# A change to a kernel

A Trainium2 kernel in raw Bass. Each change is traced through the code before it is run; then its result is given, and at the end why.

## The inputs

From the reference program:

~~~python
kernel_name = 'mk_macaron_d1_jaxref_r4_7463c1'
~~~

The reference program's inputs, by name, type and shape:

~~~text
L0_attn_x: float32 [4, 1024, 256]
L0_attn_Wq: float32 [256, 256]
L0_attn_bq: float32 [256]
L0_attn_Wk: float32 [256, 256]
L0_attn_bk: float32 [256]
L0_attn_Wv: float32 [256, 256]
L0_attn_bv: float32 [256]
L0_attn_Wo: float32 [256, 256]
L0_attn_bo: float32 [256]
L0_attn_J_attn: float32 [16, 16, 16]
L0_attn_lambda_attn: float32 []
L0_ffn_Wg: float32 [256, 8]
L0_ffn_W_in: float32 [8, 256, 1024]
L0_ffn_W_out: float32 [8, 512, 256]
~~~

## The kernel

This version passes the check below. Parts that the changes do not touch are left out, as marked.

~~~python
from contextlib import ExitStack
import concourse.bass as bass
from concourse import mybir
F32 = mybir.dt.float32
F32R = mybir.dt.float32r
BF16 = mybir.dt.bfloat16
I32 = mybir.dt.int32
ALU = mybir.AluOpType
ACT = mybir.ActivationFunctionType
AX = mybir.AxisListType
P = 128
BATCH, SEQ, D = 4, 1024, 256
TOK = BATCH * SEQ
NT = TOK // P
KD = D // P
EXP, TOPK, FF = 8, 2, 512
CAP = 1280
ST = CAP // P
KF = FF // P
ROW = D + 1
NOWHERE = 1 << 20
LN_EPS = 1e-5
CHUNKS = [(0, 512), (512, 512), (1024, 256)]
class Kit:
# ... lines 25 to 32 left out
    def part(self, eng):
        eng.sem_inc(self.step_sem("parted"), 1)
    def sb(self, name, shape, dt=F32, ctx=None):
        return (ctx or self.ctx).enter_context(self.nc.sbuf_tensor(name, shape, dt))
    def ps(self, name, shape, ctx=None, dt=F32):
        return (ctx or self.ctx).enter_context(self.nc.psum_tensor(f"{name}_psum", shape, dt))
# ... lines 39 to 48 left out
    def sem(self, name):
        return self.ctx.enter_context(self.nc.semaphore(name))
# ... lines 51 to 58 left out
def constants(kit):
    nc = kit.nc
    c = {
        "ident": kit.sb("ident", [P, P]),
# ... lines 63 to 65 left out
        "mask": kit.sb("mask", [P, QC]),
# ... lines 67 to 70 left out
MASKED = -1e38
HEADS, HD = 16, 16
GH = 4
NG = HEADS // GH
HP = 32
PACK = 6 * HD
KT = SEQ // P
QC = 512
def build_constants(kit, c, x_dram):
# ... lines 80 to 82 left out
    with nc.Block() as block:
# ... lines 84 to 92 left out
        def _(pool):
            link = chain(kit, pool, "pool_step")
            for name, v in (("ident", 0.0), ("ident_bf", 0.0), ("before_bf", 1.0), ("ones_bf", 1.0),
                            ("mask", 0.0)):
                link(nc.gpsimd.memset(c[name][:], v))
            for name in ("ident", "ident_bf"):
# ... lines 99 to 102 left out
            link(nc.gpsimd.affine_select(out=c["mask"][:, QC - P:], in_=c["mask"][:, QC - P:], compare_op=ALU.is_ge,
                                         fill=MASKED, base=0, pattern=[[-1, P]], channel_multiplier=1))
# ... lines 105 to 123 left out
W_PARTS = [(z * NIN // 2, (z + 1) * NIN // 2) for z in range(2)] + [(NIN, NIN + NOUT)]
def expert_weights(kit, ctx, r):
    sb = lambda n, dt=F32: kit.sb(f"e{r}_{n}", [P, NIN + NOUT], dt, ctx)
    return {"raw": sb("w_raw"), "hi": [sb(f"w_hi{u}", F32R) for u in range(2)], "lo": [sb(f"w_lo{u}", F32R) for u in range(2)]}
def load_weights(eng, weights, w_in_dram, w_out_dram, e, sem):
    eng.dma_start(weights["raw"][:, 0:NIN].rearrange("p (k f) -> p k f", k=KD),
                  w_in_dram.rearrange("e (k p) f -> p (e k) f", p=P)[:, bass.ds(e * KD, KD), :]).then_inc(sem, 16)
    eng.dma_start(weights["raw"][:, NIN:].rearrange("p (k d) -> p k d", k=KF),
                  w_out_dram.rearrange("e (k p) d -> p (e k) d", p=P)[:, bass.ds(e * KF, KF), :]).then_inc(sem, 16)
def route(kit, c, r, wg_dram, w_in_dram, w_out_dram, disp, ydram, gates, weights):
    nc, x = kit.nc, c["x"]
    U = 4
    with ExitStack() as ctx:
        sb = lambda n, s, dt=F32: kit.sb(f"r{r}_{n}", s, dt, ctx)
        ps = lambda n, s: kit.ps(f"r{r}_{n}", s, ctx)
# ... lines 139 to 161 left out
        tp = [ps(f"tp{u}", [P, KD, P]) for u in range(2)]
        lg_ps = [ps(f"lg{u}", [P, 512]) for u in range(2)]
        within_ps = ps("within", [P, TOPK * NT * EXP])
        total_ps = ps("total", [P, TOPK * NT * EXP])
        (wg_in, blank_ready, filled, stats_done, root_ready, root_done, normed, row_kept,
         tposed, xnT_ready, logits_done, lg_free, centred, powered, hot_ready, counted,
         ids_ready, routed, ids_moved, w_loaded, w_split, w_rest) = kit.sems_again(
            "route", "wg_in blank_ready filled stats_done root_ready root_done normed row_kept "
            "tposed xnT_ready logits_done lg_free centred powered hot_ready counted "
            "ids_ready routed ids_moved w_loaded w_split w_rest")
        sent0, sent1 = kit.sems(f"r{r}_sent", "0 1")
        with nc.Block() as block:
            @block.sync
            def _(sp):
                sp.dma_start(wg[:], wg_dram.rearrange("(k p) e -> p k e", p=P)).then_inc(wg_in, 16)
                load_weights(nc.sync, weights, w_in_dram, w_out_dram, 0, w_loaded)
# ... lines 178 to 209 left out
            def _(dve):
# ... lines 211 to 218 left out
                dve.sem_inc(tposed, U)
                dve.sem_inc(row_kept, U)
# ... lines 221 to 282 left out
                nc.vector.tensor_tensor(weights["lo"][0][:], weights["raw"][:], weights["hi"][0][:].bitcast(F32),
                                        ALU.subtract).then_inc(w_rest, 1)
# ... lines 285 to 287 left out
            def _(act):
                act.wait_ge(root_ready, 1)
                nc.scalar.activation(rstd[:], tmp[2][:], ACT.Sqrt).then_inc(root_done, 1)
                act.sem_inc(logits_done, 2)
# ... lines 292 to 300 left out
                act.wait_ge(w_loaded, 32)
                nc.scalar.copy(weights["hi"][0][:], weights["raw"][:]).then_inc(w_split, 1)
            @block.tensor
            def _(pe):
                pe.wait_ge(wg_in, 16)
                pe.sem_inc(lg_free, 2)
                pe.sem_inc(xnT_ready, 2)
                def transposes(t, u):
                    pe.wait_ge(normed, t + 1)
                    pe.wait_ge(xnT_ready, t + 1)
                    for k in range(KD):
                        last = nc.tensor.transpose(tp[u % 2][:, k, :], stage[u][:, k * P:(k + 1) * P], c["ident"][:])
                    last.then_inc(tposed, 1)
                def project(t, u):
                    pe.wait_ge(xnT_ready, t + 3)
                    pe.wait_ge(lg_free, t + 1)
                    for k in range(KD):
                        last = nc.tensor.matmul(lg_ps[u % 2][:, 0:EXP], xnT[u % 2][:, k, :], wg[:, k, :],
                                                start=(k == 0), stop=(k == KD - 1))
                    last.then_inc(logits_done, 1)
                with nc.tensor.Fori(0, NT // U) as i:
                    for u in range(U):
                        transposes(i * U + u, u)
                        if u:
                            project(i * U + u - 1, u - 1)
                    project(i * U + U - 1, U - 1)
                pe.wait_ge(hot_ready, 1)
                nc.tensor.matmul(within_ps[:], c["before_bf"][:], hot_bf[:], start=True, stop=True)
                nc.tensor.matmul(total_ps[:], c["ones_bf"][:], hot_bf[:], start=True, stop=True).then_inc(counted, 1)
def experts(kit, c, r, w_in_dram, w_out_dram, disp, ydram, spare, weights):
    nc = kit.nc
    with ExitStack() as ctx:
        sb = lambda n, s, dt=F32: kit.sb(f"e{r}_{n}", s, dt, ctx)
        ps = lambda n, s: kit.ps(f"e{r}_{n}", s, ctx)
        w_raw, w_hi, w_lo = weights["raw"], weights["hi"], weights["lo"]
        slots = [sb(f"slots{u}", [P, ST * ROW]) for u in range(2)]
        s_hi, s_lo = sb("s_hi", [P, KD, CAP], F32R), sb("s_lo", [P, KD, CAP], F32R)
        act_a = [sb(f"act_a{u}", [P, 512]) for u in range(2)]
        hid = [sb(f"hid{u}", [P, 512]) for u in range(2)]
        h_hi = [sb(f"h_hi{u}", [P, KF, 512], F32R) for u in range(2)]
        h_lo = [sb(f"h_lo{u}", [P, KF, 512], F32R) for u in range(2)]
        res = [sb(f"res{u}", [P, D]) for u in range(4)]
        tp = ps("tp", [P, KD, 512])
        a_ps = [ps(f"a{u}", [P, 512]) for u in range(2)]
        g_ps = [ps(f"g{u}", [P, 512]) for u in range(2)]
        o_ps = [ps(f"o{u}", [P, 512]) for u in range(2)]
        (w_loaded, w_split, w_rest, s_tposed, s_hi_done, s_lo_done, a_done, g_done, gelu_done, hid_done,
         h_hi_done, h_lo_done, o_done, res_ready, slots_free) = kit.sems_again(
            "experts", "w_loaded w_split w_rest s_tposed s_hi_done s_lo_done a_done g_done gelu_done hid_done "
            "h_hi_done h_lo_done o_done res_ready slots_free")
        slots_in = kit.sems_again("experts_slots_in", "0 1")
        y_sent = kit.sems(f"e{r}_y_sent", "0 1 2 3")
        NC, NW = len(CHUNKS), len(W_PARTS)
        w_in_at = lambda w, k, f: w[:, k * 2 * FF + f * P:k * 2 * FF + (f + 1) * P]
        w_out_at = lambda w, k: w[:, NIN + k * D:NIN + (k + 1) * D]
        HID0, O0, RES0, Y0 = 2, 2 * ST, 2, 16
        RB = len(res)
        sent_in = lambda q, n: len([m for m in range(n) if m % RB == q])
        BODY = 2 * ST
        SENT = sent_in(0, BODY) * 16
        assert all(sent_in(q, BODY) * 16 == SENT for q in range(RB))
        m_ = lambda u, ci, f: (u * NC + ci) * KF + f
        def in_turn(eng, body):
            with eng.Fori(0, EXP // 2 - 1) as i:
                body(i, 0, True)
                body(i, 1, True)
            body(EXP // 2 - 1, 0, True)
            body(EXP // 2 - 1, 1, False)
        with nc.Block() as block:
            @block.sync
            def _(sp):
                sp.sem_inc(w_rest, NW)
                disp_v = disp.rearrange("(q j) c -> q (j c)", j=ST)
# ... lines 374 to 384 stand in the diff
                    load_next(i * 2 + 2, 0)
                    load_next(i * 2 + 3, 1)
            @block.gpsimd
            def _(pool):
                last_row = nc.gpsimd.to_reg(TOPK * TOK - 1)
                link = chain(kit, pool, "pool_step")
                for q in range(RB):
                    link(nc.gpsimd.memset(res[q][:], 0.0))
                for q in range(RB):
                    nc.gpsimd.dma_start(spare[q], res[q][:, 0:16]).then_inc(y_sent[q], Y0)
                def body(i, u, more):
                    e = i * 2 + u
                    def rests(ci):
                        n = CHUNKS[ci][1]
                        for f in range(KF):
                            m = e * NC * KF + ci * KF + f
                            pool.wait_ge(h_hi_done, m + 1)
                            hh = h_hi[(u * NC + ci) % 2][:, f, 0:n]
                            nc.gpsimd.tensor_tensor(h_lo[(u * NC + ci) % 2][:, f, 0:n], hid[m_(u, ci, f) % 2][:, 0:n],
                                                    hh.bitcast(F32), ALU.subtract).then_inc(h_lo_done, 1)
                    def send(ci):
                        c0, n = CHUNKS[ci]
                        for j in range(c0 // P, (c0 + n) // P):
                            pool.wait_ge(res_ready, e * ST + j + 1 + RES0)
                            kit.part(pool)
                            at = bass.IndirectOffsetOnAxis(
                                ap=slots[u][:, j * ROW + D:j * ROW + D + 1].bitcast(I32), axis=0)
                            nc.gpsimd.indirect_dma_start(ydram, at, res[(u * ST + j) % RB][:], None,
                                                         bounds_check=last_row,
                                                         oob_is_err=False).then_inc(y_sent[(u * ST + j) % RB], 16)
                    rests(0)
                    for q in range(RB):
                        pool.wait_ge(y_sent[q], Y0 + i * SENT + sent_in(q, u * ST) * 16)
                    pool.sem_inc(slots_free, 1)
                    rests(1)
                    send(0)
                    rests(2)
                    send(1)
                    send(2)
                in_turn(nc.gpsimd, body)
                for q in range(RB):
                    pool.wait_ge(y_sent[q], Y0 + EXP // 2 * SENT)
            @block.vector
            def _(dve):
                dve.sem_inc(o_done, O0)
                def slots_lo(e, ci):
                    c0, n = CHUNKS[ci]
                    dve.wait_ge(s_hi_done, e * NC + ci + 1)
                    nc.vector.tensor_tensor(s_lo[:, :, c0:c0 + n], tp[:, :, 0:n],
                                            s_hi[:, :, c0:c0 + n].bitcast(F32), ALU.subtract).then_inc(s_lo_done, 1)
                def body(i, u, more):
                    e = i * 2 + u
                    def hidden(ci):
                        n = CHUNKS[ci][1]
                        h = (u * NC + ci) % 2
                        c0 = CHUNKS[ci - 2][0] + CHUNKS[ci - 2][1] - (0 if ci >= 2 else CAP)
                        dve.wait_ge(o_done, e * ST + c0 // P + O0)
                        for f in range(KF):
                            m = e * NC * KF + ci * KF + f
                            q = m_(u, ci, f) % 2
                            dve.wait_ge(gelu_done, m + 1)
                            dve.wait_ge(g_done, m + 1)
                            dve.wait_ge(h_lo_done, m + 1)
                            nc.vector.tensor_tensor(hid[q][:, 0:n], act_a[q][:, 0:n], g_ps[q][:, 0:n],
                                                    ALU.mult).then_inc(hid_done, 1)
                            dve.wait_ge(hid_done, m + 1 + HID0)
                            nc.vector.tensor_copy(h_hi[h][:, f, 0:n], hid[q][:, 0:n]).then_inc(h_hi_done, 1)
                    def weights_rest(z):
                        a, b = W_PARTS[z]
                        dve.wait_ge(w_split, e * NW + z + 1)
                        nc.vector.tensor_tensor(w_lo[1 - u][:, a:b], w_raw[:, a:b], w_hi[1 - u][:, a:b].bitcast(F32),
                                                ALU.subtract).then_inc(w_rest, 1)
# ... lines 457 to 472 left out
            def _(act):
                act.sem_inc(hid_done, HID0)
                act.sem_inc(h_lo_done, HID0)
# ... lines 476 to 479 left out
                def body(i, u, more):
# ... lines 481 to 497 left out
                    def weights_high(z):
                        a, b = W_PARTS[z]
                        if z == 0:
                            act.wait_ge(w_loaded, (e + 1) * 32)
# ... lines 502 to 524 left out
            def _(pe):
                pe.sem_inc(s_lo_done, 1)
                pe.sem_inc(res_ready, RES0)
                def transposes(e, u, tile, ci):
# ... lines 529 to 532 left out
                    for j in range(n // P):
                        for k in range(KD):
                            at = (c0 // P + j) * ROW + k * P
                            last = nc.tensor.transpose(tp[:, k, j * P:(j + 1) * P], slots[u][:, at:at + P], c["ident"][:])
                    last.then_inc(s_tposed, 1)
                def body(i, u, more):
                    e = i * 2 + u
                    def up(ci):
                        c0, n = CHUNKS[ci]
                        pe.wait_ge(s_lo_done, e * NC + ci + 2)
                        if ci == 0:
                            pe.wait_ge(w_rest, (e + 1) * NW)
                        for f in range(KF):
# ... lines 546 to 548 left out
                            for half, bank, done in ((0, a_ps, a_done), (KF, g_ps, g_done)):
                                terms = [(w, s, k) for k in range(KD)
                                         for w, s in ((w_hi[u], s_hi), (w_hi[u], s_lo), (w_lo[u], s_hi))]
                                for z, (w, s, k) in enumerate(terms):
                                    last = nc.tensor.matmul(bank[q][:, 0:n], w_in_at(w, k, half + f),
                                                            s[:, k, c0:c0 + n], start=(z == 0),
                                                            stop=(z == len(terms) - 1))
                                last.then_inc(done, 1)
                    def down(ci):
# ... lines 558 to 560 left out
                        for j in range(n // P):
# ... lines 562 to 565 left out
                            for z, (w, s, k) in enumerate(terms):
                                last = nc.tensor.matmul(o_ps[(u * ST + c0 // P + j) % 2][:, 0:D],
                                                        s[:, k, j * P:(j + 1) * P], w_out_at(w, k),
                                                        start=(z == 0), stop=(z == len(terms) - 1))
                            last.then_inc(o_done, 1)
# ... lines 571 to 585 left out
def combine(kit, c, r, ydram, gates, out_dram):
    nc, x = kit.nc, c["x"]
    U = 4
    with ExitStack() as ctx:
        y = [kit.sb(f"c{r}_y{u}", [P, TOPK, U, D], F32, ctx) for u in range(2)]
        mixed, first, stored = kit.sems(f"c{r}", "mixed first stored")
        y_in = kit.sems(f"c{r}_y_in", "0 1")
        with nc.Block() as block:
            @block.sync
            def _(sp):
                yv = ydram.rearrange("(k t p) d -> p k t d", k=TOPK, p=P)
                sp.sem_inc(mixed, 2 * U)
# ... lines 598 to 604 left out
            def _(dve):
                with nc.vector.Fori(0, NT // U // 2) as i:
                    for u in range(2):
                        s = i * 2 + u
                        dve.wait_ge(y_in[u], (i + 1) * 16 * TOPK)
                        for k in range(TOPK):
                            if k:
                                dve.wait_ge(first, (s + 1) * U)
                            for v in range(U):
                                t = s * U + v
                                xt = x[:, bass.ds(t * D, D)]
                                nc.vector.scalar_tensor_tensor(
                                    xt, y[u][:, k, v, :], gates[:].rearrange("p k t -> p (k t)")[:, bass.ds(t + k * NT, 1)],
                                    xt, ALU.mult, ALU.add).then_inc(mixed if k else first, 1)
            if out_dram is not None:
# ... lines 620 to 627 left out
def project(kit, c, w, packs, v_dram):
    nc, x = kit.nc, c["x"]
    U = QC // P
    with ExitStack() as ctx:
        sb = lambda n, s, dt=F32: kit.sb(f"q_{n}", s, dt, ctx)
        ps = lambda n, s: kit.ps(f"q_{n}", s, ctx)
# ... lines 634 to 636 left out
        NW = 3 * KD * D
        w_raw = sb("w_raw", [P, NW + KD * P])
        w_hi, w_lo = (sb(n, [P, NW + KD * P], F32R) for n in ("w_hi", "w_lo"))
# ... lines 640 to 643 left out
        x_hi, x_lo = (sb(n, [P, KD, QC], F32R) for n in ("x_hi", "x_lo"))
        full = {n: [sb(f"{n}{u}", [P, QC]) for u in range(KD)] for n in ("q", "tq", "t", "k", "tk")}
        tq_hi, tq_lo = ([sb(f"{n}{u}", [P, QC], F32R) for u in range(KD)] for n in ("tq_hi", "tq_lo"))
        pack = [sb(f"pack{u}", [P, 8, QC], F32R) for u in range(KD)]
        vals = sb("vals", [P, U, HEADS, HP])
        tp = ps("tp", [P, KD, QC])
        y_ps = [ps(f"y{u}", [P, QC]) for u in range(2)]
        t_ps = [ps(f"t{u}", [P, QC]) for u in range(KD)]
        v_ps = [ps(f"v{u}", [P, QC]) for u in range(2)]
# ... lines 653 to 657 left out
        jt = lambda a, g: a[:, NW + g * P:NW + (g + 1) * P]
        N_W = 3 + 2 * KD + 2 + HEADS
        Q_HI, Q_LO, T_HI, T_LO, K_HI, K_LO, TK_HI, TK_LO = range(8)
        with nc.Block() as block:
            @block.sync
            def _(sp):
# ... lines 664 to 672 left out
                for h in range(HEADS):
                    r0 = h * HD % P
                    sp.dma_start(w_raw[r0:r0 + HD, NW + h * HD:NW + (h + 1) * HD], w["J"][h]).then_inc(w_in, 16)
                for sem, n in ((pool_lo, 6), (tq_rest, 2), (lo_done, 2), (t_read, 2), (full_done, 8), (chunk_out, 16), (v_out, 16)):
                    sp.sem_inc(sem, n)
                with nc.sync.Fori(0, BATCH) as b:
                    for half in range(2):
                        i = b * 2 + half
                        for g in range(KD):
                            sp.wait_ge(pool_lo, 6 + (i + 1) * 6 - (3 if g == 0 else 0))
                            kit.part(sp)
                            sp.wait_ge(lo_done, 2 + (i + 1) * 2 - (1 if g == 0 else 0))
                            sp.dma_start(packs.rearrange("a b (g p) c -> b g p a c", p=P)[bass.ds(b, 1), g, :, :, half * QC:(half + 1) * QC]
# ... lines 686 to 688 left out
                        for g in range(NG):
                            sp.dma_start(v_dram.rearrange("(b g) t p c -> b g t p c", g=NG)
                                         [bass.ds(b, 1), g, half * U:(half + 1) * U, :, :].rearrange("o t p c -> p (o t) c"),
                                         vals[:, :, g * GH:(g + 1) * GH, :].rearrange("p u h c -> p u (h c)")).then_inc(v_out, 16)
# ... lines 693 to 695 left out
            def _(pool):
                nc.gpsimd.memset(w_raw[:, NW:], 0.0).then_inc(j_zero, 1)
# ... lines 698 to 707 left out
            def _(dve):
# ... lines 709 to 721 left out
                dve.sem_inc(tposed, 1)
                with nc.vector.Fori(0, 2 * BATCH) as i:
# ... lines 724 to 731 left out
                    for g in range(KD):
# ... lines 733 to 742 left out
                        nc.vector.tensor_scalar(full["t"][g][:], t_ps[g][:], lam[:, 0:1], None, ALU.mult).then_inc(t_read, 1)
# ... lines 744 to 754 left out
            def _(act):
# ... lines 756 to 758 left out
                with nc.scalar.Fori(0, 2 * BATCH) as i:
                    act.wait_ge(tposed, i + 2)
                    nc.scalar.copy(x_hi[:], tp[:]).then_inc(x_hi_done, 1)
                    for g in range(KD):
                        for m in range(2):
# ... lines 764 to 768 left out
                            if m == 0:
                                nc.scalar.activation(full["q"][g][:], y_ps[n % 2][:], ACT.Identity, bias=bias[:, 2, g:g + 1],
                                                     scale=0.25).then_inc(full_done, 1)
                            else:
                                nc.scalar.activation(full["k"][g][:], y_ps[n % 2][:], ACT.Identity,
                                                     bias=bias[:, 1, g:g + 1]).then_inc(full_done, 1)
                            nc.scalar.activation(full[names[1]][g][:], y_ps[n % 2][:], ACT.Tanh,
                                                 bias=bias[:, m, g:g + 1]).then_inc(full_done, 1)
            @block.tensor
            def _(pe):
                pe.wait_ge(w_split, 1)
                pe.sem_inc(x_lo_done, 1)
                pe.sem_inc(v_read, 2)
                def split_product(out, terms, last_sem):
                    for z, (a, b) in enumerate(terms):
                        last = nc.tensor.matmul(out, a, b, start=(z == 0), stop=(z == len(terms) - 1))
                    last.then_inc(last_sem, 1)
                with nc.tensor.Fori(0, 2 * BATCH) as i:
                    pe.wait_ge(x_lo_done, i + 1)
                    for u in range(U):
                        pe.wait_ge(normed, i * U + u + 1)
                        for k in range(KD):
                            last = nc.tensor.transpose(tp[:, k, u * P:(u + 1) * P], stage[u][:, k * P:(k + 1) * P], c["ident"][:])
                    last.then_inc(tposed, 1)
                    pe.wait_ge(x_lo_done, i + 2)
                    def q_or_k(g, m):
                        n = g * 2 + m
                        if n >= 2:
                            pe.wait_ge(full_done, 8 + i * 8 + (n - 1) * 2)
                        else:
                            pe.wait_ge(full_done, 8 + i * 8)
                        split_product(y_ps[n % 2][:], [(wt(a, m, k, g * P, P), b[:, k, :]) for k in range(KD)
                                                       for a, b in ((w_hi, x_hi), (w_hi, x_lo), (w_lo, x_hi))], y_done)
                    def tangents(g):
                        pe.wait_ge(tq_rest, 2 + i * 2 + g + 1)
                        pe.wait_ge(t_read, i * 2 + 2)
                        split_product(t_ps[g][:], [(jt(w_hi, g), tq_hi[g][:]), (jt(w_hi, g), tq_lo[g][:]),
                                                   (jt(w_lo, g), tq_hi[g][:])], t_done)
                    def values(u):
                        pe.wait_ge(v_read, i * U + u + 1)
                        split_product(v_ps[u % 2][:, 0:D], [(a[:, k, u * P:(u + 1) * P], wt(b, 2, k, 0, D)) for k in range(KD)
                                                            for a, b in ((x_hi, w_hi), (x_lo, w_hi), (x_hi, w_lo))], v_done)
                    q_or_k(0, 0)
                    q_or_k(0, 1)
                    tangents(0)
                    q_or_k(1, 0)
                    q_or_k(1, 1)
                    tangents(1)
                    for u in range(U):
                        values(u)
def attend(kit, c, packs, v_dram, o_dram, bo_dram):
    nc, x = kit.nc, c["x"]
    GROUPS = BATCH * NG
    NB = 3
    def diagonal(k0):
        return [(k0, 0, 0, QC, 0), (k0 + 3, 7 * P, 3 * P, P, P), (k0 + 1, 4 * P, P, 3 * P, 0)], [(k0 + 2, 0, 2 * P, 2 * P, 0)]
    A0, B0 = diagonal(0)
    A1, B1 = diagonal(4)
    full_pair = lambda k0: [(k0, 0, 0, QC, 0), (k0 + 1, QC, 0, QC, 0)]
    STEPS = [(0, A0), (0, B0), (1, full_pair(0)), (1, full_pair(2)), (1, A1), (1, B1)]
    WIDTH = [1024, 256, 1024, 1024, 1024, 256]
    NS = len(STEPS)
    UNITS = [(qt, part) for qt in range(KT) for part in range(1 + (qt >= 4))]
    NU = len(UNITS)
    with ExitStack() as ctx:
        sb = lambda n, s, dt=F32: kit.sb(f"a_{n}", s, dt, ctx)
        ps = lambda n, s: kit.ps(f"a_{n}", s, ctx)
        qp = [sb(f"qp{u}", [PACK + 1, GH, SEQ], F32R) for u in range(NB)]
        kp = [sb(f"kp{u}", [PACK + 1, GH, SEQ], F32R) for u in range(NB)]
        vg = [sb(f"vg{u}", [P, KT, GH, HP]) for u in range(NB)]
        wts = [sb(f"wts{u}", [P, GH, 2 * QC]) for u in range(2)]
        parts = [sb(f"parts{u}", [P, KT, 2]) for u in range(2)]
# ... lines 841 to 852 stand in the diff
        loaded = kit.sems("a_loaded", "0 1 2")
        row_in = kit.sems("a_row_in", "0 1 2 3")
        stored = kit.sems("a_stored", "0 1")
        NL = 13
# ... lines 857 to 864 stand in the diff
                for u in range(NB):
                    body(i, u, False)
            body(GROUPS // NB, 0, True)
        with nc.Block() as block:
            @block.sync
            def _(sp):
                sp.dma_start(bo[:], bo_dram.partition_broadcast(P)).then_inc(bo_in, 16)
                def load(gi, u):
                    for block_row, (qa, ka) in enumerate(((0, 4), (0, 5), (1, 4), (2, 6), (2, 7), (3, 6))):
                        for t, a in ((qp, qa), (kp, ka)):
                            sp.dma_start(t[u][block_row * HD:(block_row + 1) * HD, :, :].bitcast(F32),
                                         packs[a].rearrange("b (g j r) c -> (b g) r j c", g=NG, j=GH)[bass.ds(gi, 1), :, :, :]
                                         .rearrange("o r j c -> (o r) j c")).then_inc(loaded[u], 16)
                    sp.dma_start(vg[u][:].rearrange("p t h c -> p t (h c)"),
                                 v_dram[bass.ds(gi, 1), :, :, :].rearrange("o t p c -> p (o t) c")).then_inc(loaded[u], 16)
                def rows(gi, u):
                    for h in range(GH):
                        sp.wait_ge(negated, gi * GH + h + 1)
                        sp.dma_start(qp[u][PACK:PACK + 1, h, :].bitcast(F32), neg[h % 2][:].bitcast(F32)).then_inc(row_in[h], 16)
                def store(g):
                    for ch in range(2):
                        sp.wait_ge(o_taken, 1 + g * 2 + ch + 1)
                        sp.dma_start(o_dram.rearrange("g p c -> (g p) c")[bass.ds(g * P, P), ch * QC:(ch + 1) * QC],
                                     o_sb[ch][:]).then_inc(stored[ch], 16)
                def next_groups(g, u, more):
                    rows(g + 1, (u + 1) % NB)
                    if more:
                        sp.wait_ge(mixed, MIX0 + (g + 1) * NS)
                        load(g + NB, u)
                    store(g)
                for g in range(NB):
                    load(g, g)
                for ch in range(2):
                    sp.sem_inc(stored[ch], OUT0)
                rows(0, 0)
                FULL = (GROUPS - NB) // NB
                with nc.sync.Fori(0, FULL) as i:
                    for u in range(NB):
                        next_groups(i * NB + u, u, True)
                for g in range(FULL * NB, GROUPS - 1):
                    next_groups(g, g % NB, g + NB < GROUPS)
                store(GROUPS - 1)
                for ch in range(2):
                    sp.wait_ge(stored[ch], OUT0 + GROUPS * 16)
            @block.gpsimd
            def _(pool):
                link = chain(kit, pool, "pool_step")
                for u in range(NB):
                    link(nc.gpsimd.memset(kp[u][PACK:PACK + 1, :, :].bitcast(F32), 1.0))
                for u in range(2):
                    link(nc.gpsimd.memset(parts[u][:], -3e38))
                pool.sem_inc(made, 1)
                pool.wait_ge(bo_in, 16)
                xv = x[:].rearrange("p (t d) -> p t d", d=D)
                nc.gpsimd.tensor_tensor(xv, xv, bo[:].unsqueeze(1).to_broadcast([P, NT, D]), ALU.add).then_inc(bo_added, 1)
                def body(i, u, last):
                    g = i * NB + u
                    for s in range(NS):
                        for z, (kt, col, q0, w, lead) in enumerate(on_diagonal(s)):
                            if z == 0:
                                pool.wait_ge(weighed, 2 + g * NS * GH + (s + 1) * GH)
                                kit.part(pool)
                            block_w = wts[(u * NS + s) % 2][:, :, col:col + P]
                            nc.gpsimd.affine_select(out=block_w, in_=block_w, compare_op=ALU.is_ge, fill=0.0, base=0,
                                                    pattern=[[0, GH], [1, P]], channel_multiplier=-1).then_inc(cleared, 1)
                groups(nc.gpsimd, body)
            @block.vector
# ... lines 932 to 952 stand in the diff
                def body(i, u, last):
                    g = i * NB + u
                    for s in range(NS):
# ... lines 956 to 975 stand in the diff
                    nc.scalar.copy(o_sb[ch][:], o_ps[:]).then_inc(o_taken, 1)
                def body(i, u, last):
                    g = i * NB + u
                    for s in range(NS):
                        for j in range(GH):
                            q = s * GH + j
                            act.wait_ge(scored, g * NS * GH + q + 1)
                            if j == 0:
                                act.wait_ge(mixed, g * NS + s + 1)
                            w = WIDTH[s]
                            nc.scalar.activation(wts[(u * NS + s) % 2][:, j, 0:w], s_ps[q % 2][:, 0:w], ACT.Exp).then_inc(weighed, 1)
# ... lines 987 to 1019 stand in the diff
                    if s == 0:
                        pe.wait_ge(row_in[j], (g + 1) * 16)
                    pe.wait_ge(weighed, g * NS * GH + q + 1)
                    for kt, col, q0, w, lead in blocks:
                        at = ch * QC + q0
                        last = nc.tensor.matmul(s_ps[q % 2][:, col - lead:col + w], kp[u][:, j, kt * P:(kt + 1) * P],
                                                qp[u][:, j, at - lead:at + w], start=True, stop=True)
                    last.then_inc(scored, 1)
                def mix(g, u, s, blocks, done):
                    ch = STEPS[s][0]
                    for kt, col, q0, w, lead in blocks:
                        if kt == 0:
                            pe.wait_ge(o_taken, 1 + g * 2 + ch)
                        if kt // 4 == ch:
                            pe.wait_ge(cleared, g * clears[NS] + clears[s + 1])
                        for j in range(GH):
                            pe.wait_ge(weighed, 2 + g * NS * GH + s * GH + j + 1)
                            last = nc.tensor.matmul(o_ps[j * HP:(j + 1) * HP, q0:q0 + w], vg[u][:, kt, j, :],
                                                    wts[(u * NS + s) % 2][:, j, col:col + w], start=(kt == 0),
                                                    stop=(kt == ch * 4 + 2), skip_group_check=True)
                    if done:
                        last.then_inc(mixed, 1)
                def body(i, u, last):
                    g = i * NB + u
                    if not last:
                        pe.wait_ge(loaded[(u + 1) % NB], (i + (u + 1) // NB + 1) * NL * 16)
                    for s in range(NS):
                        for j in range(GH):
# ... lines 1048 to 1055 stand in the diff
                                part = blocks[:cut] if j == 1 else blocks[cut:]
                                if len(blocks) == 1:
                                    part = blocks if j == 3 else []
# ... lines 1059 to 1073 stand in the diff
    U = QC // P
    with ExitStack() as ctx:
        wo = kit.sb("p_wo", [P, KD, D], F32, ctx)
        sums = kit.sb("p_sums", [P, QC], F32, ctx)
        o, inv, mean = ([kit.sb(f"p_{n}{u}", [P, KD, QC], F32, ctx) for u in range(2)] for n in ("o", "inv", "mean"))
        y_ps = [kit.ps(f"p_y{u}", [P, QC], ctx) for u in range(2)]
        wo_in, sums_in, inverted, inv_out, averaged, y_done, y_read = kit.sems(
            "p", "wo_in sums_in inverted inv_out averaged y_done y_read")
        o_in = kit.sems("p_o_in", "0 1")
        NL = KD * 2
        assert BATCH * HEADS * SEQ == P * QC
        with nc.Block() as block:
            @block.sync
            def _(sp):
                of_heads = o_dram.rearrange("g (j r) (a c) -> (g j) r a c", j=GH, a=2)
                sp.dma_start(sums[:], of_heads[:, HD, :, :]).then_inc(sums_in, 16)
                sp.dma_start(wo[:], wo_dram.rearrange("(k p) d -> p k d", p=P)).then_inc(wo_in, 16)
                sp.wait_ge(inverted, 1)
                sp.dma_start(inv_dram, sums[:]).then_inc(inv_out, 16)
                sp.wait_ge(inv_out, 16)
                sp.sem_inc(averaged, 2)
                inv_of = inv_dram.rearrange("(h a) c -> h a c", a=2)
                HK = P // HD
                with nc.sync.Fori(0, BATCH) as b:
                    for half in range(2):
                        sp.wait_ge(averaged, b * 2 + half + 1)
                        for k in range(KD):
                            heads = bass.ds(b * HEADS + k * HK, HK)
                            sp.dma_start(o[half][:, k, :], of_heads[heads, 0:HD, half, :]).then_inc(o_in[half], 16)
                            sp.dma_start(inv[half][:, k, :], inv_of[heads, half:half + 1, :]
                                         .to_broadcast([HK, HD, QC])).then_inc(o_in[half], 16)
            @block.vector
            def _(dve):
                dve.wait_ge(sums_in, 16)
                nc.vector.reciprocal(sums[:], sums[:]).then_inc(inverted, 1)
                dve.sem_inc(y_done, 2 * U)
                with nc.vector.Fori(0, BATCH) as b:
                    def average(half):
                        i = b * 2 + half
                        dve.wait_ge(o_in[half], (b + 1) * NL * 16)
                        dve.wait_ge(y_done, (i + 1) * U)
                        nc.vector.tensor_tensor(mean[half][:], o[half][:], inv[half][:], ALU.mult).then_inc(averaged, 1)
                    def add(half):
                        for u in range(U):
                            t = (b * 2 + half) * U + u
                            dve.wait_ge(y_done, 2 * U + t + 1)
                            xt = x[:, bass.ds(t * D, D)]
                            nc.vector.tensor_tensor(xt, y_ps[u % 2][:, 0:D], xt, ALU.add).then_inc(y_read, 1)
                    average(0)
                    average(1)
                    add(0)
                    add(1)
                dve.wait_ge(y_read, NT + 2)
            @block.tensor
            def _(pe):
                pe.wait_ge(wo_in, 16)
                pe.sem_inc(y_read, 2)
                with nc.tensor.Fori(0, BATCH) as b:
                    for half in range(2):
                        i = b * 2 + half
                        pe.wait_ge(averaged, i + 1 + 2)
                        for u in range(U):
                            t = i * U + u
                            pe.wait_ge(y_read, t + 1)
                            for k in range(KD):
                                last = nc.tensor.matmul(y_ps[u % 2][:, 0:D], mean[half][:, k, u * P:(u + 1) * P], wo[:, k, :],
                                                        start=(k == 0), stop=(k == KD - 1))
                            last.then_inc(y_done, 1)
def program(nc, x, w, out):
    with ExitStack() as ctx:
# ... lines 1144 to 1151 left out
        v_dram = scratch("values", (BATCH * NG, KT, P, GH * HP))
        o_dram = scratch("attended", (BATCH * NG, P, SEQ))
        inv_dram = scratch("inverse_sums", (P, QC))
        build_constants(kit, c, x)
        def mixture(r, to):
            with ExitStack() as both:
                weights = expert_weights(kit, both, r)
                route(kit, c, r, w["Wg"], w["W_in"], w["W_out"], disp[r], ydram, gates, weights)
                experts(kit, c, r, w["W_in"], w["W_out"], disp[r], ydram, spare, weights)
# ... lines 1161 to 1184 left out
~~~

## The check

Each version is built for the chip and then run in the instruction-level simulator with its race detector on. The run must end, and the outputs must be finite and agree with the reference within bounds. A version can fail by a data race, a semaphore race, a deadlock, NaN or inf, wrong values, a read of memory that it has not written, or a refusal by the build. The simulator fills memory that was never written with NaN and refuses most reads of bytes that still belong to an earlier tile.

## Change 1, to the kernel above

~~~diff
--- before.py
+++ after.py
@@ -374,11 +374,11 @@
                 def load_slots(e, u):
                     sp.dma_start(slots[u][:], disp_v[bass.ds(e * P, P), :]).then_inc(slots_in[u], 16)
                 def load_next(e, u, first=False):
+                    sp.wait_ge(w_rest, e * NW)
+                    load_weights(nc.sync, weights, w_in_dram, w_out_dram, e, w_loaded)
                     if not first:
                         sp.wait_ge(slots_free, e)
                     load_slots(e, u)
-                    sp.wait_ge(w_rest, e * NW)
-                    load_weights(nc.sync, weights, w_in_dram, w_out_dram, e, w_loaded)
                 load_slots(0, 0)
                 load_next(1, 1, first=True)
                 with nc.sync.Fori(0, EXP // 2 - 1) as i:
@@ -841,12 +841,12 @@
         tops = [sb(f"tops{u}", [P, KT]) for u in range(2)]
         neg = [sb(f"neg{u}", [KT, P], F32R) for u in range(2)]
         o_sb = [sb(f"o_sb{u}", [P, QC]) for u in range(2)]
-        masked = [sb(f"masked{u}", [P, QC], BF16) for u in range(2)]
+        masked = [sb(f"masked{u}", [P, QC], BF16) for u in range(3)]
         bo = sb("bo", [P, D])
         s_ps = [ps(f"s{u}", [P, 2 * QC]) for u in range(2)]
-        m_ps = [ps(f"m{u}", [P, QC]) for u in range(2)]
+        NM = 3
+        m_ps = [ps(f"m{u}", [P, QC]) for u in range(NM)]
         o_ps = ps("o", [P, QC])
-        t_ps = ps("t", [P, QC])
         (made, bo_in, scored, weighed, cleared, mixed, maxed, max_read, topped, turned, negated, o_taken,
          bo_added) = kit.sems(
             "a", "made bo_in scored weighed cleared mixed maxed max_read topped turned negated o_taken bo_added")
@@ -857,8 +857,17 @@
         MIX0, OUT0 = 2, 16
         on_diagonal = lambda s: [b for b in STEPS[s][1] if b[0] // 4 == STEPS[s][0]]
         clears = [sum(len(on_diagonal(z)) for z in range(s)) for s in range(NS + 1)]
-        m_b = lambda h, z: (h * NU + z) % 2
         TURNS = (8, 15, 20)
+        UNITS_AT = lambda q: [(q // 6, 2 * (q % 6) + d) for d in range(2)]
+        FIRST = [(h, z) for h in range(GH) for z in (*range(NU), None)]
+        ORDER = [e for q in range(NS * GH) for e in UNITS_AT(q) + ([(TURNS.index(q), None)] if q in TURNS else [])]
+        ORDER.append((GH - 1, None))
+        assert len(ORDER) % NM == 1 and FIRST[-NM:] == ORDER[-NM:]
+        def bank(ub, order, entry):
+            return (ub + order.index(entry)) % NM
+        def before(n, order, entry):
+            at = order.index(entry) - NM
+            return (n, order[at]) if at >= 0 else (n - 1, ORDER[at])
         def groups(eng, body):
             assert GROUPS % NB == 1
             with eng.Fori(0, GROUPS // NB) as i:
@@ -932,21 +941,21 @@
             def _(dve):
                 dve.wait_ge(made, 1)
                 dve.sem_inc(turned, 2)
-                def maxima(n, h, units):
-                    for z in units:
+                def maxima(n, ub, order, units):
+                    for h, z in units:
                         qt, part = UNITS[z]
                         m = n * GH * NU + h * NU + z
                         dve.wait_ge(maxed, m + 1)
                         width = (qt + 1) * P - part * QC if part or qt < 4 else QC
-                        top, seen = parts[h % 2][:, qt, part:part + 1], m_ps[m_b(h, z)][:, 0:width]
+                        top, seen = parts[h % 2][:, qt, part:part + 1], m_ps[bank(ub, order, (h, z))][:, 0:width]
                         if (qt + 1) * P == part * QC + width:
                             kit.part(dve)
-                            nc.vector.tensor_tensor_reduce(masked[m_b(h, z)][:, 0:width], seen, c["mask"][:, QC - width:], 1.0, MASKED,
+                            nc.vector.tensor_tensor_reduce(masked[bank(ub, order, (h, z))][:, 0:width], seen, c["mask"][:, QC - width:], 1.0, MASKED,
                                                            ALU.add, ALU.max, top).then_inc(max_read, 1)
                         else:
                             nc.vector.reduce_max(top, seen, AX.X).then_inc(max_read, 1)
                         if z == NU - 1:
-                            dve.wait_ge(max_read, m + 1 + 2)
+                            dve.wait_ge(max_read, m + 1)
                             dve.wait_ge(turned, n * GH + h + 1)
                             nc.vector.reduce_max(tops[h % 2][:], parts[h % 2][:], AX.X).then_inc(topped, 1)
                             dve.wait_ge(topped, n * GH + h + 1)
@@ -956,20 +965,19 @@
                         for j in range(GH):
                             q = s * GH + j
                             if not last:
-                                maxima(g + 1, q // 6, (2 * (q % 6), 2 * (q % 6) + 1))
-                for h in range(GH):
-                    maxima(0, h, range(NU))
+                                maxima(g + 1, (u + 1) % NB, ORDER, UNITS_AT(q))
+                maxima(0, 0, FIRST, [e for e in FIRST if e[1] is not None])
                 groups(nc.vector, body)
             @block.scalar
             def _(act):
                 act.sem_inc(mixed, 2)
-                def negate(n, h):
+                def negate(n, ub, order, h):
                     act.wait_ge(turned, n * GH + h + 1 + 2)
                     if h >= 2:
                         act.wait_ge(row_in[h - 2], (n + 1) * 16)
                     else:
                         act.wait_ge(row_in[h + 2], n * 16)
-                    nc.scalar.activation(neg[h % 2][:], t_ps[0:KT, 0:P], ACT.Copy, scale=-1.0).then_inc(negated, 1)
+                    nc.scalar.activation(neg[h % 2][:], m_ps[bank(ub, order, (h, None))][0:KT, 0:P], ACT.Copy, scale=-1.0).then_inc(negated, 1)
                 def take(g, ch):
                     act.wait_ge(mixed, 2 + g * NS + (2, 6)[ch])
                     act.wait_ge(stored[ch], OUT0 + g * 16)
@@ -987,33 +995,37 @@
                             if s == 2 and j == 3:
                                 take(g, 0)
                             if not last and q in TURNS:
-                                negate(g + 1, TURNS.index(q))
+                                negate(g + 1, (u + 1) % NB, ORDER, TURNS.index(q))
                     take(g, 1)
                     if not last:
-                        negate(g + 1, 3)
+                        negate(g + 1, (u + 1) % NB, ORDER, GH - 1)
                 for h in range(GH):
-                    negate(0, h)
+                    negate(0, 0, FIRST, h)
                 groups(nc.scalar, body)
             @block.tensor
             def _(pe):
                 pe.wait_ge(made, 1)
                 pe.sem_inc(weighed, 2)
-                pe.sem_inc(max_read, 2)
                 pe.sem_inc(o_taken, 1)
-                def max_unit(n, ub, h, z):
+                def free_bank(n, order, entry, first):
+                    if first and order.index(entry) < NM:
+                        return
+                    n, (h, z) = before(n, order, entry)
+                    if z is None:
+                        pe.wait_ge(negated, n * GH + h + 1)
+                    else:
+                        pe.wait_ge(max_read, n * GH * NU + h * NU + z + 1)
+                def max_unit(n, ub, order, h, z, first=False):
                     qt, part = UNITS[z]
-                    m = n * GH * NU + h * NU + z
-                    pe.wait_ge(max_read, m + 1)
-                    bank = m_ps[m_b(h, z)]
+                    free_bank(n, order, (h, z), first)
                     width = (qt + 1) * P - part * QC if part or qt < 4 else QC
                     stream = max(width, 2 * P)
-                    last = nc.tensor.matmul(bank[:, 0:stream], qp[ub][0:PACK, h, qt * P:(qt + 1) * P],
-                                            kp[ub][0:PACK, h, part * QC:part * QC + stream], start=True, stop=True)
-                    last.then_inc(maxed, 1)
-                def turn(n, h):
+                    nc.tensor.matmul(m_ps[bank(ub, order, (h, z))][:, 0:stream], qp[ub][0:PACK, h, qt * P:(qt + 1) * P],
+                                     kp[ub][0:PACK, h, part * QC:part * QC + stream], start=True, stop=True).then_inc(maxed, 1)
+                def turn(n, ub, order, h):
                     pe.wait_ge(topped, n * GH + h + 1)
-                    pe.wait_ge(negated, n * GH + h)
-                    nc.tensor.transpose(t_ps[0:KT, 0:P], tops[h % 2][:], c["ident"][:]).then_inc(turned, 1)
+                    free_bank(n, order, (h, None), False)
+                    nc.tensor.transpose(m_ps[bank(ub, order, (h, None))][0:KT, 0:P], tops[h % 2][:], c["ident"][:]).then_inc(turned, 1)
                 def score(g, u, s, j):
                     ch, blocks = STEPS[s]
                     q = s * GH + j
@@ -1048,8 +1060,8 @@
                             q = s * GH + j
                             score(g, u, s, j)
                             if not last:
-                                for z in (2 * (q % 6), 2 * (q % 6) + 1):
-                                    max_unit(g + 1, (u + 1) % NB, q // 6, z)
+                                for h, z in UNITS_AT(q):
+                                    max_unit(g + 1, (u + 1) % NB, ORDER, h, z)
                             if s and j % 2:
                                 blocks = STEPS[s - 1][1]
                                 cut = (len(blocks) + 1) // 2
@@ -1059,15 +1071,15 @@
                                 if part:
                                     mix(g, u, s - 1, part, j == 3)
                             if not last and q in TURNS:
-                                turn(g + 1, TURNS.index(q))
+                                turn(g + 1, (u + 1) % NB, ORDER, TURNS.index(q))
                     mix(g, u, NS - 1, STEPS[NS - 1][1], True)
                     if not last:
-                        turn(g + 1, 3)
+                        turn(g + 1, (u + 1) % NB, ORDER, GH - 1)
                 pe.wait_ge(loaded[0], NL * 16)
                 for h in range(GH):
                     for z in range(NU):
-                        max_unit(0, 0, h, z)
-                    turn(0, h)
+                        max_unit(0, 0, FIRST, h, z, first=True)
+                    turn(0, 0, FIRST, h)
                 groups(nc.tensor, body)
 def project_out(kit, c, o_dram, inv_dram, wo_dram):
     nc, x = kit.nc, c["x"]
~~~

### Trace

1. Hunks in order.
- `load_next`: the `w_rest` wait and `load_weights` move ahead of the `slots_free` wait and `load_slots`. Touches `raw`, `slots`, `w_loaded`, `slots_in`.
- Allocation: `masked` goes from 2 to 3 tiles, `m_ps` from 2 to 3, and `t_ps` goes.
- Helpers: `m_b` is replaced by `UNITS_AT`, `FIRST`, `ORDER`, `bank`, `before`.
- Vector: `maxima` takes `(h, z)` entries; its `max_read` wait loses the +2.
- Scalar: `negate` reads an `m_ps` bank.
- Tensor: `pe.sem_inc(max_read, 2)` goes. `free_bank` is new, `max_unit` uses it, and `turn` uses it in place of its `negated` wait.

2. Space. `s_ps` is 2 tiles of 1024 fp32, so 4 banks. `m_ps` takes 3 and `o_ps` 1, which makes 8 of 8. SBUF grows by 512 bf16 = 1024 bytes per partition. The printed tiles of `attend` come to about 152 KB, and `x` adds 32 KB, far under 208 KiB.

3. Is `raw` overwritten early by the first hunk? `load_next(2)` now waits only for `w_rest` >= 6. Of that, 3 come from `sp.sem_inc(w_rest, NW)` and 3 from `weights_rest(0..2)` for expert 1. Each of those waits for its part's `w_split`, so both the scalar and the vector read of `raw` have ended. `sp.wait_ge(w_rest, e * NW)` still stands directly before the load.

4. Did the old order protect anything else? Weights for e+1 used to be loaded after `slots_free` >= e+1, which implied that every output of expert e-1 had been sent, and so that PE had finished with `w_hi[1 - u]`. Now `w_loaded` can reach (e+1)*32 earlier, and `weights_high` writes `w_hi[1 - u]`. What holds it back?
Where `weights_high(0)` is called is left out, but the passing version bounds it. For e >= 1 the old load needed the pool's `sem_inc(slots_free, 1)` of body e. That follows `rests(0)`, which needs `h_hi_done` for all four f of chunk 0. `hidden(0)` makes those after `gelu_done`, and the gelus are scalar work. A `weights_high(0)` placed before those gelus would have deadlocked the old version, so scalar has already consumed chunk 0's `a_done` of expert e. That increment sits on PE matmuls of `up(0)`, and the Trainium skill's tensor engine page says matmuls complete in program order. PE's calls in `body` are left out; with `down` of e-1 in its own body, its reads of `w_hi[1 - u]` precede that increment. `w_lo[1 - u]` follows through `w_split`. Nothing printed contradicts this, though a small doubt remains.

5. Can this queue now block? `w_rest` >= e*NW is met in body e-2, with no need of slots e. `slots_free` >= e comes in body e-1. For e=2 these are bodies 0 and 1, so the later wait is now second, and `load_slots` is issued no later than it could be before. The `first=True` call passes at `w_rest` = 3. `w_loaded` still receives 32 per expert, and the next pair is issued only after the earlier one was consumed.

6. Index tables. `UNITS` has 4 + 4*2 = 12 entries, so NU = 12. `ORDER` has 24*2 + 3 + 1 = 52 entries, and 52 % 3 = 1. `FIRST` has 4*13 = 52. Both end in (3,10), (3,11), (3,None), so the assert holds. Entry k of group n has the global number 52n + k, which is n + k mod 3. The calls pass `(u + 1) % NB` for n = g+1, which is n % 3; the prologue passes 0. So `bank` is one continuous rotation over the groups, with the previous user always three entries back.

7. Does PE issue in `ORDER`? At each q: `score`, the two units, mixes, then `turn` if q is 8, 15 or 20; the last turn follows the final mix. The turns have indices 18, 33, 44 and 51. This agrees with the table. The prologue issues twelve units and then a turn per head, which is `FIRST`.

8. Wait counts. `max_read` rises only on vector, once per unit, in h, z order, so `n * GH * NU + h * NU + z + 1` is the exact completion. `negated` rises once per head, so `n * GH + h + 1` is exact.
- Prologue: indices 0 to 2 return early. Index 3, (0,3), waits for `max_read` >= 1. Turn (0,None), index 12, follows unit (0,9), `max_read` >= 10. Index 15, (1,2), waits for `negated` >= 1.
- Group 1: index 0 waits for (0,(3,10)), `max_read` >= 47. Index 2 waits for `negated` >= 4.
- Middle, n=7: index 21 waits for `negated` >= 29, the reader of turn 18.
- Last, n=15: index 51 follows index 48, unit (3,9), `max_read` >= 15*48+46.
Scalar and PE therefore never hold one bank together, nor vector and PE.

9. Vector's own order. `dve.wait_ge(max_read, m + 1)` counts only its own increments now that the seed of 2 is gone, so `parts` is complete before `reduce_max`. No other printed wait uses `max_read`. Is `masked` rewritten unordered? Its index is the bank. The matmul feeding the later write waited for the earlier reader of that bank, through `negated` if a turn lay between; the older `max_read` wait was then passed earlier in PE's program. Then `maxed` carries the order to vector.

10. Does `turn` lose anything by dropping `negated >= n*GH+h`? That wait guarded `t_ps`. `tops[h % 2]` is guarded by `topped` and by vector's `turned` wait, both unchanged. `neg` is guarded by `row_in`, unchanged.

11. Deadlock. At q=10 PE waits for the negation of head 0. Scalar does it after the exp of q=8, and the turn at q=8 came earlier on PE. Index 36 at q=17 needs head 1's negation, placed after exp 15. Index 47 at q=22 needs head 2's, after exp 20; that waits for `row_in[0]` >= (n+1)*16, whose DMA needs only head 0's negation and a sync queue past `store(g-1)`. That store's `o_taken` comes from group g-1, taken already. Index 2 of the next group, at q=1, needs head 3's negation, which scalar does before that body and after the final turn. `topped` for head h needs the turn of h-2: at q=23 head 3 needs the q=15 turn. No cycle appears. In the prologue, head 2's negation needs `row_in[0]` >= 16, fed by `rows(0, 0)` after `negated` >= 1.

12. Operands. The transpose is fp32 into [8,128] of a bank, and the next matmul has `start=True` and overwrites. `tensor_tensor_reduce` still has one PSUM input. `bank` is now a function, and the local of that name is gone from `max_unit`. Columns read, `0:width`, were written by `stream >= width`.

13. Weighing. No fault was found. The riskiest access is the transpose and its neighbours sharing the `m_ps` rotation, closed by `pe.wait_ge(negated, n * GH + h + 1)` and the 52 % 3 = 1 assert. The lesser doubt is `w_hi` after the moved load, since part of that code is left out. The forecast is that the version passes.

Verdict before the run: it passes the check (chance of passing: 88 in 100).

### Result

The version passed the check.

## Why change 1 passed

A near version failed with a data race:

~~~text
RaceCondition: Single-core race (core 0)
WRITE(a_masked0) without proper synchronization with prior op WRITE(a_masked0) which is DVE instruction #703, but this WRITE is only synchronized with DVE instructions through #702.
Prior Instruction I-5006 : DVE TENSOR_TENSOR_REDUCE_ADD_MAX out=[dt.bfloat16@a_masked0_set:[[512, 128], [1, 128]], dt.float32@a_parts0_set:[[16, 128], [1, 1]]] in=[dt.float32@a_m0_psum_set:[[512, 128], [1, 128]], dt.float32@mask_set+384:[[512, 128], [1, 128]], -100000000000000000000000000000000000000, 1] isa_opcode=174 verify=True op_name=TENSOR_TENSOR_REDUCE_ADD_MAX rd1_en=True subdim=0 shape=CustomDveShape.TTSS imm2=0.0 row=1 perf_max=0 stateful=False 
[cut]
~~~

From that version to this one (the hunks that bear on the fault; 2 others are left out):

~~~diff
--- before.py
+++ after.py
@@ -842,5 +842,5 @@
         neg = [sb(f"neg{u}", [KT, P], F32R) for u in range(2)]
         o_sb = [sb(f"o_sb{u}", [P, QC]) for u in range(2)]
-        masked = [sb(f"masked{u}", [P, QC], BF16) for u in range(2)]
+        masked = [sb(f"masked{u}", [P, QC], BF16) for u in range(3)]
         bo = sb("bo", [P, D])
         s_ps = [ps(f"s{u}", [P, 2 * QC]) for u in range(2)]
@@ -865,5 +865,5 @@
         assert len(ORDER) % NM == 1 and FIRST[-NM:] == ORDER[-NM:]
         def bank(ub, order, entry):
-            return m_ps[(ub + order.index(entry)) % NM]
+            return (ub + order.index(entry)) % NM
         def before(n, order, entry):
             at = order.index(entry) - NM
@@ -948,8 +948,8 @@
                         dve.wait_ge(maxed, m + 1)
                         width = (qt + 1) * P - part * QC if part or qt < 4 else QC
-                        top, seen = parts[h % 2][:, qt, part:part + 1], bank(ub, order, (h, z))[:, 0:width]
+                        top, seen = parts[h % 2][:, qt, part:part + 1], m_ps[bank(ub, order, (h, z))][:, 0:width]
                         if (qt + 1) * P == part * QC + width:
                             kit.part(dve)
-                            nc.vector.tensor_tensor_reduce(masked[z % 2][:, 0:width], seen, c["mask"][:, QC - width:], 1.0, MASKED,
+                            nc.vector.tensor_tensor_reduce(masked[bank(ub, order, (h, z))][:, 0:width], seen, c["mask"][:, QC - width:], 1.0, MASKED,
                                                            ALU.add, ALU.max, top).then_inc(max_read, 1)
                         else:
~~~

The place that could most easily break is vector's scratch output `masked`, because PE now runs three banks ahead instead of two. Between the units of one head, vector is ordered only through PE: a later matmul waits in `free_bank` for the reader three entries back in `FIRST` or `ORDER`, then raises `maxed`, on which vector waits.

This version indexes scratch and bank by the same number, `masked[bank(ub, order, (h, z))]`, with three tiles. A rewrite of one tile is therefore always covered by a bank wait. Where a turn was the last user of the bank, that turn had already waited on `max_read`.

The near version kept `masked[z % 2]` with two tiles. Units z and z+2 shared a tile, but PE for z+2, where no turn lay between, waited only for the entry before z, or for nothing among the first three. The message fits: a write of `a_masked0` is ordered through #702, one short of #703. Instruction I-5006 writes `a_masked0` with width 128 from `a_m0_psum` into the start of `a_parts0`, likely unit (0,0); the later write is likely (0,2), which `free_bank` lets through unchecked. In the passing kernel `pe.wait_ge(max_read, m + 1)`, seeded by 2, covered a distance of two.

That this same-engine rewrite on vector must be synchronized with the earlier write comes from the message. No printed line reads `masked`, so harm on a chip is unlikely (not run).

The trace in hindsight. The forecast was right. Step 9 decided it: it tied `masked` to the bank rotation, the tie that the near version lacks, and covered the case of a turn lying between. Step 13 ranked the transposes in the rotation as riskiest instead. One claim is false as worded: step 9, "No other printed wait uses `max_read`"; `free_bank` has `pe.wait_ge(max_read, n * GH * NU + h * NU + z + 1)`, whose count step 8 itself quotes, and its counts agree with losing the seed. Step 4 rested on left-out call order in `body`; the pass settles its `w_hi` doubt for the simulator only. The counts 52, 47, 29 and 15*48+46 recompute.

To carry over. When a PSUM rotation is deepened and the writer's wait moves from two uses back to three, check every scratch tile of the reading engine that relied on the old distance, even one that nothing reads.
